# A change to a kernel

A Trainium2 kernel in raw Bass. Each change is traced through the code before it is run; then its result is given, and at the end why.

## The inputs

From the reference program:

~~~python
kernel_name = 'mk_perceiver_d2_seqx_r8_5f9300'
~~~

The reference program's inputs, by name, type and shape:

~~~text
x: float32 [2, 128, 256]
ctx_2048: float32 [2, 2048, 256]
L0_xattn_Wq: float32 [256, 256]
L0_xattn_Wk: float32 [256, 256]
L0_xattn_Wv: float32 [256, 256]
L0_attn_w_q: float32 [256, 2048]
L0_attn_b_q: float32 [2048]
L0_attn_w_k: float32 [256, 2048]
L0_attn_b_k: float32 [2048]
L0_attn_w_v: float32 [256, 2048]
L0_attn_b_v: float32 [2048]
L0_attn_w_o: float32 [2048, 256]
L0_attn_b_o: float32 [256]
L0_ffn_w1: float32 [682, 256]
L0_ffn_w3: float32 [682, 256]
L0_ffn_w2: float32 [256, 682]
L1_xattn_decay: float32 []
L1_xattn_W_in: float32 [256, 256]
L1_xattn_b_in: float32 [256]
L1_xattn_W_out: float32 [256, 256]
L1_xattn_b_out: float32 [256]
L1_xattn_gamma: float32 [256]
L1_xattn_beta: float32 [256]
L1_attn_W_mem: float32 [256, 288]
L1_attn_conv_k: float32 [4, 1, 288]
L1_attn_W_q: float32 [256, 512]
L1_attn_theta: float32 [1, 1, 32, 8, 8]
L1_attn_decay_slopes: float32 [28]
L1_attn_anchor_slopes: float32 [4]
L1_attn_score_scale: float32 [32]
L1_attn_W_re: float32 [32, 8, 48]
L1_attn_W_im: float32 [32, 8, 48]
L1_attn_norm_scale: float32 [1, 1, 32, 8]
L1_attn_W_out: float32 [768, 256]
L1_ffn_gate_w: float32 [16, 256]
L1_ffn_expert_gate_up: float32 [16, 352, 256]
L1_ffn_expert_down: float32 [16, 256, 176]
L1_ffn_shared_gate_up: float32 [1408, 256]
L1_ffn_shared_down: float32 [256, 704]
L1_ffn_shared_gate_vec: float32 [1, 256]
~~~

## The kernel

This version passes the check below. Parts that the changes do not touch are left out, as marked.

~~~python
from contextlib import ExitStack
import math
import concourse.bass as bass
from concourse import mybir
F32 = mybir.dt.float32
F16 = mybir.dt.float16
F32R = mybir.dt.float32r
U32 = mybir.dt.uint32
ALU = mybir.AluOpType
ACT = mybir.ActivationFunctionType
AX_X = mybir.AxisListType.X
P = 128
B, L, D = 2, 128, 256
KT = D // P
M = 2048
MB = M // P
NB = B * MB
XH, XD = 32, 8
GROUPS = XH // 4
SUBS = 4
ACC_BANKS = (7, 5)
CTX_SLOTS = V_SLOTS = P_SLOTS = 4
VP = 34
AH, AD = 16, 128
HID, HT_FFN = 682, 6
FCHUNK = HT_FFN * D // 4
CK, CH, CM = 32, 8, 8
NF = CK * CH * CM
FT = NF // P
CONV = 4
SW = 48
E, TOPK, EI = 16, 4, 176
SHARED = 4
UNITS = E + SHARED
ORDER = tuple(range(E, UNITS)) + tuple(range(E))
DT = 28
TWO_PI = 2.0 * math.pi
ARENA = 9792
ROUND_MAGIC = 1.5 * 2.0 ** 23
def build_program(nc, io):
    ctx = ExitStack()
    with ctx:
        sems = {}
        def sem(name):
            if name not in sems:
                sems[name] = ctx.enter_context(nc.semaphore(name))
            return sems[name]
        def sb(name, shape, dt=F32):
            return ctx.enter_context(nc.sbuf_tensor("sb_" + name, shape, dt))
        ps = ctx.enter_context(nc.psum_tensor("ps", [P, 8, 512], F32))
# ... lines 51 to 98 left out
        def cut(start, n):
            return arena[:, start:start + n]
        halves = sb("halves", [P, 4096], F32R)
        wkv_half = halves[:, 0:2048].rearrange("p (c k n) -> p c k n", c=2, k=KT)
        ctx_half = halves[:, 2048:3072].rearrange("p (s c k m) -> p s c k m", s=2, c=2, k=KT)
        HALF_PRODUCTS = ((0, 0), (1, 0), (0, 1))
        o = 0
        ctxT = cut(o, 4 * 256).rearrange("p (s k m) -> p s k m", s=4, k=KT); o += 1024
        kraw = cut(o, 512).rearrange("p (s n) -> p s n", s=2); o += 512
        kms = cut(o, 64).rearrange("p (s n) -> p s n", s=2); o += 64
# ... lines 109 to 156 left out
        LN_OF = {"xattn": 0, "attn": 1, "ffn": 2, "summary": 3, "summary2": 4, "phase": 5, "moe": 6}
        WARM = {0: 20, 1: 24, 2: 24, 5: 75, 6: 24}
        @block.sync
        def _(sp):
            sp.dma_start(x[:], io["x"].rearrange("b l d -> l b d")).then_inc(sem("x_loaded"), 16)
            sp.dma_start(id32[:], io["id32"]).then_inc(sem("x_loaded"), 16)
            sp.dma_start(ctxT[:, 0], io["ctx"][0]).then_inc(sem("ctx_loaded0"), 16)
            sp.dma_start(w_xq, io["w_xq"]).then_inc(sem("wq_loaded"), 16)
            sp.dma_start(decay[:], io["decay"]).then_inc(sem("decay_loaded"), 16)
            sp.dma_start(ctxT[:, 1], io["ctx"][1]).then_inc(sem("ctx_loaded1"), 16)
            sp.dma_start(id16[:], io["id16"]).then_inc(sem("id16_loaded"), 16)
            for s in range(2, CTX_SLOTS):
                sp.dma_start(ctxT[:, s], io["ctx"][s]).then_inc(sem(f"ctx_loaded{s}"), 16)
            rest = list(loads)
            for m in range(CTX_SLOTS, NB):
                sp.wait_ge(sem("ctx_weighted"), m - CTX_SLOTS + 1)
                sp.dma_start(ctxT[:, m % CTX_SLOTS], io["ctx"][m]).then_inc(sem(f"ctx_loaded{m % CTX_SLOTS}"), 16)
                if rest:
                    name, dst, src = rest.pop(0)
                    sp.dma_start(dst, src).then_inc(sem(name), 16)
            sp.wait_ge(sem("ctx_weighted"), NB)
            sp.wait_ge(sem("geo_summed"), 4)
            sp.dma_start(w_q4[:], io["w_q4"]).then_inc(sem("late_loaded"), 16)
            sp.wait_ge(sem("scores_done"), 2 * NB)
            sp.dma_start(w_ri[:], io["w_ri"]).then_inc(sem("w_ri_loaded"), 16)
            sp.dma_start(w_out2, io["w_out2"]).then_inc(sem("late_loaded"), 16)
# ... lines 183 to 225 left out
        Y_BANKS = (0, 7, 1)
# ... lines 227 to 229 left out
        H = cut(0, B * UNITS * EI).rearrange("p (b n) -> p b n", b=B)
        HT = cut(7040, 4 * 512).rearrange("p (s t b n) -> p s t b n", s=4, t=2, b=B)
# ... lines 232 to 243 left out
        def layer_norm(dve, k, add=None, src=x, normed=True, apart=False):
            def normalise(b):
                dve.wait_ge(sem("ln_rstd"), B * k + b + 1)
                nc.vector.tensor_scalar(xn[:, b], src[:, b], mv[:, b, 0:1], rstd[:, b:b + 1], ALU.subtract,
                                        ALU.mult).then_inc(sem("ln_normed"), 1)
# ... lines 249 to 255 left out
            if not normed:
                dve.wait_ge(sem("ln_stats"), B * (k + 1))
            for b in range(B if normed and not apart else 0):
                normalise(b)
        def ln_copy(dve, n, bank):
            dve.wait_ge(sem("ln_transposed"), n + 1)
            nc.vector.tensor_copy(xnT[:, :, :, 3:], ps[:, bank].rearrange("p (k b l) -> p k b l", k=KT, b=B)
                                  ).then_inc(sem("xnT_ready"), 1)
        def split_x(dve, half, bank, name):
            t = ps[:, bank].rearrange("p (k n) -> p k n", k=KT)
            high = half[:, 0] if half.dtype == F16 else half[:, 0].bitcast(F32)
            nc.vector.tensor_copy(half[:, 0], t).then_inc(sem(name + "_high"), 1)
            dve.wait_ge(sem(name + "_high"), 1)
            nc.vector.tensor_tensor(half[:, 1], t, high, ALU.subtract).then_inc(sem(name + "_low"), 1)
        def ln_rstd(act, k, batch=None):
            for b in range(B) if batch is None else (batch,):
                act.wait_ge(sem("ln_stats"), B * k + b + 1)
                nc.scalar.activation(lnv[:, b:b + 1], mv[:, b, 1:2], ACT.Ln, bias=1e-5).then_inc(sem("ln_log"), 1)
                act.wait_ge(sem("ln_log"), B * k + b + 1)
                nc.scalar.activation(rstd[:, b:b + 1], lnv[:, b:b + 1], ACT.Exp, scale=-0.5).then_inc(sem("ln_rstd"), 1)
        def keep_warm(n, bank):
            o = ones[:].bitcast(F16)
            for _ in range(n):
                nc.tensor.matmul(ps[:, bank, 0:256], o[:, 0:P], o, start=True, stop=True)
        def ln_transpose(pe, k, bank):
            if k == LN_OF["attn"]:
                pe.wait_ge(sem("heads_taken"), 1)
                keep_warm(WARM[k], 7)
            elif k != LN_OF["xattn"]:
                keep_warm(WARM[k], 0)
            for b in range(B):
                pe.wait_ge(sem("ln_normed"), B * (k - (k > LN_OF["summary2"])) + b + 1)
                for kt in range(KT):
                    i = nc.tensor.transpose(ps[:, bank, (kt * B + b) * P:(kt * B + b + 1) * P],
                                            xn[:, b, kt * P:(kt + 1) * P], id32[:])
            i.then_inc(sem("ln_transposed"), 1)
        steps = [0]
        def step(dve, ins):
            steps[0] += 1
            ins.then_inc(sem("dve_step"), 1)
            dve.wait_ge(sem("dve_step"), steps[0])
        def tensor_attention(pe):
            T = nc.tensor
            ln_transpose(pe, LN_OF["attn"], 7)
            pe.wait_ge(sem("w_attn"), loaded["w_attn"])
            def project_values(g):
                pe.wait_ge(sem("wv_low"), g + 1)
                if g:
                    pe.wait_ge(sem("v_copied"), g)
                for b in range(B):
                    for n, (c, d) in enumerate(HALF_PRODUCTS):
                        for kt in range(KT):
                            ins = T.matmul(ps[:, 2, b * 256:b * 256 + 256], xa_half[:, c, kt, b * P:b * P + P],
                                           wv_half[:, d, kt], start=(n + kt == 0), stop=(n == 2 and kt == KT - 1))
                ins.then_inc(sem("v_projected"), 1)
            for i in range(AH + 4):
                if i < AH:
# ... lines 313 to 315 left out
                    for w in range(2):
                        for n, (c, d) in enumerate(HALF_PRODUCTS):
                            if i == w == 0 and n != 1:
                                pe.wait_ge(sem(("xa_high", None, "xa_low")[n]), 1)
                            for kt in range(KT):
                                ins = T.matmul(ps[:, i % 2, w * 256:w * 256 + 256], qk_half[:, i % 2, c, w, kt],
                                               xa_half[:, d, kt], start=(n + kt == 0), stop=(n == 2 and kt == KT - 1))
                    ins.then_inc(sem("qk_projected"), 1)
                if i < AH and i % 2 == 0:
                    project_values(i // 2)
                h = i - 1
# ... lines 327 to 375 left out
        def output_head(pe, h):
            pe.wait_ge(sem("o_taken"), h + 1)
            for b in range(B):
                ins = nc.tensor.matmul(ps[:, 6 + b, 0:D], oT_at[:, h, b * P:b * P + P], w_o[:, h],
                                       start=(h == 0), stop=(h == AH - 1))
                if h == AH - 1:
                    ins.then_inc(sem("attn_out"), 1)
        def head_weights(i):
            return w_qkv[:, 0:2, :, i * AD:(i + 1) * AD]
        def head_high(act, i):
            if i >= 2:
                act.wait_ge(sem("qk_projected"), i - 1)
            for w in range(2):
                nc.scalar.copy(qk_half[:, i % 2, 0, w], head_weights(i)[:, w]).then_inc(sem("qk_high"), 1)
        def value_weights(g):
            return w_qkv[:, 2, :, g * 256:(g + 1) * 256]
        def values_high(act, g):
            if g:
                act.wait_ge(sem("v_projected"), g)
            nc.scalar.copy(wv_half[:, 0], value_weights(g)).then_inc(sem("wv_high"), 1)
        def pool_attention(pool):
            def head_low(i):
                pool.wait_ge(sem("qk_high"), 2 * (i + 1))
                for w in range(2):
                    ins = nc.gpsimd.tensor_tensor(qk_half[:, i % 2, 1, w], head_weights(i)[:, w],
                                                  qk_half[:, i % 2, 0, w].bitcast(F32), ALU.subtract)
                ins.then_inc(sem("qk_low"), 1)
            def values_low(g):
                pool.wait_ge(sem("wv_high"), g + 1)
                nc.gpsimd.tensor_tensor(wv_half[:, 1], value_weights(g), wv_half[:, 0].bitcast(F32), ALU.subtract
                                        ).then_inc(sem("wv_low"), 1)
# ... lines 407 to 413 left out
        def scalar_attention(act):
            act.wait_ge(sem("w_attn"), loaded["w_attn"])
            act.wait_ge(sem("kv_projected"), NB)
            ln_rstd(act, LN_OF["attn"], 0)
            head_high(act, 0)
# ... lines 419 to 432 left out
            def take_values(g):
                act.wait_ge(sem("v_projected"), g + 1)
                if g >= 4:
                    act.wait_ge(sem("o_summed"), 2 * g - 6)
                nc.scalar.copy(v_at[:, g % 4].rearrange("p b n -> p (b n)"), ps[:, 2]).then_inc(sem("v_copied"), 1)
            for i in range(AH + 2):
                if i < AH and i % 2 == 0:
                    take_values(i // 2)
                h = i - 1
# ... lines 442 to 450 left out
                if 0 <= h < AH:
                    act.wait_ge(sem("p_turned"), h + 1)
                    if h >= 2:
                        act.wait_ge(sem("o_summed"), h - 1)
                    nc.scalar.copy(pT_at[:, h % 2], ps[:, 4, 0:256].rearrange("p (b n) -> p b n", b=B)
                                   ).then_inc(sem("pT_taken"), 1)
                if i + 2 < AH:
# ... lines 458 to 460 left out
        def vector_attention(dve, add_previous):
            V = nc.vector
# ... lines 463 to 467 left out
            def ternary(w, s):
                n = slice(s * FCHUNK, (s + 1) * FCHUNK)
                if w + s:
                    dve.wait_ge(sem("ffn_ternary"), 4 * w + s)
                step(dve, V.tensor_scalar(below, w_ffn[:, w, n], fsc[:, w + 9:w + 10], None, ALU.is_lt))
                V.scalar_tensor_tensor(w_tern[w][:, n], w_ffn[:, w, n], fsc[:, w + 6:w + 7], below, ALU.is_gt,
                                       ALU.subtract).then_inc(sem("ffn_ternary"), 1)
            for i in range(AH + 3):
# ... lines 476 to 505 left out
                if i == 1:
                    dve.wait_ge(sem("ctx_weighted"), NB)
                    dve.wait_ge(sem("geo_summed"), 4)
                    V.tensor_reduce(gsum[:], gsums[:], AX_X, ALU.add).then_inc(sem("u_ready"), 1)
# ... lines 510 to 536 left out
            def add(b):
                dve.wait_ge(sem("attn_out"), b + 1)
                step(dve, V.tensor_tensor(x[:, b], x[:, b], ps[:, 6 + b, 0:D], ALU.add))
            return add
        def tensor_ffn(pe):
            T = nc.tensor
            ln_transpose(pe, LN_OF["ffn"], 0)
            pe.wait_ge(sem("ffn_ternary"), 12)
            for j in range(HT_FFN + 2):
# ... lines 546 to 557 left out
                if t >= 0:
                    pe.wait_ge(sem("g_split"), t + 1)
                    pe.wait_ge(sem("w2_ready"), 1)
                    for b in range(B):
                        for c in range(2):
                            i = T.matmul(ps[:, 5 + b, 0:D], g_half[:, t % 4, c, b * P:b * P + P],
                                         w2_tern[:, t * D:(t + 1) * D], start=(t + c == 0), stop=(t == HT_FFN - 1 and c == 1))
                    i.then_inc(sem("g_used"), 1)
        def scalar_ffn(act):
# ... lines 567 to 569 left out
            act.wait_ge(sem("ffn_ternary"), 12)
            nc.scalar.copy(w2_tern, w_tern[2]).then_inc(sem("w2_ready"), 1)
            for j in range(HT_FFN + 1):
                if j < HT_FFN:
# ... lines 574 to 579 left out
                if t >= 0:
                    act.wait_ge(sem("g_ready"), t + 1)
                    if t >= 4:
                        act.wait_ge(sem("g_used"), t - 3)
                    nc.scalar.copy(g_half[:, t % 4, 0], gT[:, t]).then_inc(sem("g_high"), 1)
        def vector_ffn(dve, add_previous):
            V = nc.vector
# ... lines 587 to 600 left out
            def add(b):
                step(dve, V.scalar_tensor_tensor(x[:, b], ps[:, 5 + b, 0:D], fsc[:, 5:6], x[:, b], ALU.mult, ALU.add))
            return add
        def vector_summary(dve, add_previous):
            V = nc.vector
            layer_norm(dve, LN_OF["summary"], add_previous)
            def add_summary(b):
                dve.wait_ge(sem("ln_normed"), B * LN_OF["summary"] + b + 1)
                step(dve, V.tensor_tensor(xn[:, b], xn[:, b], sumo[:, b], ALU.add))
            layer_norm(dve, LN_OF["summary2"], add_summary, xn, normed=False)
            def add(b):
                step(dve, V.scalar_tensor_tensor(xn[:, b], xn[:, b], mv[:, b, 0:1], vecs[:, 1], ALU.subtract, ALU.mult))
                dve.wait_ge(sem("ln_rstd"), B * LN_OF["summary2"] + b + 1)
                dve.wait_ge(sem("beta_added"), b + 1)
                step(dve, V.scalar_tensor_tensor(x[:, b], xn[:, b], rstd[:, b:b + 1], x[:, b], ALU.mult, ALU.add))
            return add
        def scalar_summary(act):
            nc.scalar.preload_act_table_set("natural_log_exp_and_others")
            ln_rstd(act, LN_OF["summary"])
            ln_rstd(act, LN_OF["summary2"])
        def tensor_phase(pe):
            T = nc.tensor
# ... lines 623 to 643 left out
            for j in range(FT + 2):
# ... lines 645 to 659 left out
                if t >= 0:
# ... lines 661 to 667 left out
                    if t == 4:
                        pe.wait_ge(sem("q4_taken"), 12)
                    if jj == 0 and kq >= 2:
                        pe.wait_ge(sem("y_scaled"), B * (kq - 1))
                    for b in range(B):
# ... lines 673 to 677 left out
            def turn_y(t):
                for u in range(2):
                    for b in range(B):
                        i = T.transpose(ps[:, Y_BANKS[t], (u * B + b) * P:(u * B + b + 1) * P],
                                        yv[:, b, (2 * t + u) * P:(2 * t + u + 1) * P], id32[:])
                i.then_inc(sem("y_turned"), 1)
            def sum_y(t):
                pe.wait_ge(sem("yT_taken"), t + 1)
                for b in range(B):
                    for u in range(2 * t, 2 * t + 2):
                        i = T.matmul(ps[:, 3 + b, 0:D], yT[:, u, b * P:b * P + P], w_out2[:, u], start=(u == 0), stop=(u == 5))
                    if t == 2:
                        i.then_inc(sem("phase_out"), 1)
# ... lines 691 to 701 left out
        def vector_phase(dve, add_previous):
            V = nc.vector
            layer_norm(dve, LN_OF["phase"], add_previous)
            ln_copy(dve, 3, 0)
            def turn(kq, b):
                return V.scalar_tensor_tensor(turns[:, kq % 2, b].rearrange("p (k m) -> p k m", m=CM),
                                              kv_z[:, b, kq * 64:kq * 64 + 64, None].to_broadcast([P, 64, CM]),
                                              1.0 / TWO_PI,
                                              theta[:, kq * 512:kq * 512 + 512].rearrange("p (k m) -> p k m", m=CM),
                                              ALU.mult, ALU.mult)
            def nearest(kq):
                s = kq % 2
                return V.tensor_scalar(frac[:, s], turns[:, s], ROUND_MAGIC, ROUND_MAGIC, ALU.add, ALU.subtract)
            def fraction(kq):
                s = kq % 2
                V.tensor_tensor(frac[:, s], turns[:, s], frac[:, s], ALU.subtract).then_inc(sem("frac_ready"), 1)
            def scale_y(kq, b):
                dve.wait_ge(sem("y_summed"), 4 * kq + 4)
                if kq >= 2:
                    dve.wait_ge(sem("y_gated"), B * (kq - 1))
                V.tensor_tensor(ysc[:, kq % 2, b], ps[:, 3 + 2 * (kq % 2) + b, 0:384].rearrange("p (k n) -> p k n", n=SW),
                                iden[:, b, kq * 8:kq * 8 + 8, None].to_broadcast([P, 8, SW]), ALU.mult
                                ).then_inc(sem("y_scaled"), 1)
            def take_y(t):
                dve.wait_ge(sem("y_turned"), t + 1)
                V.tensor_copy(yT[:, 2 * t:2 * t + 2], ps[:, Y_BANKS[t]].rearrange("p (u n) -> p u n", u=2)
                              ).then_inc(sem("yT_taken"), 1)
# ... lines 729 to 752 left out
            for j in range(FT):
# ... lines 754 to 762 left out
                if kq >= 2:
                    dve.wait_ge(sem("state_used"), 2 * j + 2)
                    V.tensor_tensor(pa[:, j % 3, 1, 0], pa[:, j % 3, 1, 0], pa[:, j % 3, 1, 1], ALU.add
                                    ).then_inc(sem("out_im"), 1)
                if kq < 2 and jj == 0:
                    dve.wait_ge(sem("cos_ready"), kq + 1)
                    for b in range(B):
                        i = turn(kq + 2, b)
                    step(dve, i)
                if kq < 2 and jj == 1:
                    nearest(kq + 2).then_inc(sem("nearest_ready"), 1)
                if kq and jj in (1, 3):
                    scale_y(kq - 1, jj // 2)
            for b in range(B):
# ... lines 777 to 784 left out
            def add(b):
                dve.wait_ge(sem("phase_out"), b + 1)
                step(dve, V.tensor_tensor(x[:, b], x[:, b], ps[:, 3 + b, 0:D], ALU.add))
            return add
        def scalar_phase(act):
# ... lines 790 to 805 left out
            def silu_y(kq):
                act.wait_ge(sem("y_scaled"), B * (kq + 1))
                if kq >= 2:
                    act.wait_ge(sem("y_gated"), B * (kq - 1))
                nc.scalar.activation(ysg[kq % 2], ysc[:, kq % 2, :, :, 24:48], ACT.Silu).then_inc(sem("y_silu"), 1)
            nc.scalar.preload_act_table_set("silu_and_others")
            def take_queries(kq):
                act.wait_ge(sem("q4_projected"), kq + 1)
                nc.scalar.copy(qf[kq][:, 0:2], ps[:, 3 + kq].rearrange("p (c n) -> p c n", c=2)).then_inc(sem("q4_taken"), 1)
                nc.scalar.activation(qf[kq][:, 2], ps[:, 3 + kq, 256:512], ACT.Copy, scale=-1.0).then_inc(sem("q4_taken"), 1)
                nc.scalar.copy(qf[kq][:, 3], ps[:, 3 + kq, 0:256]).then_inc(sem("q4_taken"), 1)
            waves(0)
            for kq in range(2):
# ... lines 819 to 828 left out
        def pool_phase(pool):
            G = nc.gpsimd
            def weigh(kq, c, made, weighted):
                pool.wait_ge(sem(made), kq + 1)
                if kq == 0:
                    pool.wait_ge(sem("pw_ready"), 1)
                r = cs[:, kq % 2, c].rearrange("p b (k n) -> p b k n", n=64)
                G.tensor_tensor(r, r, pw[:, :, kq * 8:kq * 8 + 8, None].to_broadcast([P, B, 8, 64]), ALU.mult
                                ).then_inc(sem(weighted), 1)
            def gate_y(kq):
                pool.wait_ge(sem("y_silu"), kq + 1)
                for b in range(B):
                    G.tensor_tensor(yv[:, b, kq * 192:kq * 192 + 192].rearrange("p (k n) -> p k n", n=24),
                                    ysc[:, kq % 2, b, :, 0:24], ysg[kq % 2][:, b], ALU.mult).then_inc(sem("y_gated"), 1)
            weigh(0, 1, "sin_ready", "im_weighted")
            for j in range(FT):
                kq, jj = j // 4, j % 4
                pool.wait_ge(sem("state_used"), 2 * j + 1)
                G.tensor_tensor(pa[:, j % 3, 0, 0], pa[:, j % 3, 0, 0], pa[:, j % 3, 0, 1], ALU.add
                                ).then_inc(sem("out_re"), 1)
                if jj == 2 and kq < 2:
                    pool.wait_ge(sem("nearest_ready"), kq + 1)
                    G.tensor_tensor(frac[:, kq % 2], turns[:, kq % 2], frac[:, kq % 2], ALU.subtract
                                    ).then_inc(sem("late_frac_ready"), 1)
                if jj == 0 and kq < 3:
                    weigh(kq + 1, 1, "sin_ready", "im_weighted")
                if jj == 1 and kq < 3:
                    weigh(kq + 1, 0, "cos_ready", "re_weighted")
                if jj == 3 and 1 <= kq < 3:
                    gate_y(kq - 1)
            gate_y(2)
        PAIRS = tuple(range(E * EI // P, DT, 2)) + tuple(range(0, E * EI // P, 2))
        def rows_of(t):
            return min(P, UNITS * EI - t * P)
        def units_of(n):
            last = PAIRS[n] + 1
            u = (last * P + rows_of(last) - 1) // EI
            return ORDER.index(u) + 1
        def unit_weights(k):
            u = ORDER[k]
            return w_gu[:, :, u * 2 * EI:(u + 1) * 2 * EI]
        def tensor_experts(pe):
            T = nc.tensor
# ... lines 872 to 881 left out
            def turn(n):
                pe.wait_ge(sem("h_ready"), B * units_of(n))
                if n >= 2:
                    pe.wait_ge(sem("HT_taken"), n - 1)
                for u in range(2):
                    t, w = PAIRS[n] + u, rows_of(PAIRS[n] + u)
                    for b in range(B):
                        i = T.transpose(ps[0:w, 6 + n % 2, (u * B + b) * P:(u * B + b + 1) * P],
                                        H[:, b, t * P:t * P + w], id32[:])
                i.then_inc(sem("H_turned"), 1)
            def down(n):
                pe.wait_ge(sem("HT_taken"), n + 1)
                if n == 0:
                    pe.wait_ge(sem("down_loaded"), 16)
                    pe.wait_ge(sem("logits_taken"), 1)
                for b in range(B):
                    for u in range(2):
                        t, w = PAIRS[n] + u, rows_of(PAIRS[n] + u)
                        i = T.matmul(ps[:, b, 0:D], HT[0:w, n % 4, u, b], w_down[0:w, t], start=(n + u == 0),
                                     stop=(n == DT // 2 - 1 and u == 1))
                    i.then_inc(sem("downed"), 1)
            for k in range(B * UNITS):
# ... lines 904 to 908 left out
                for n, (d, c) in enumerate(HALF_PRODUCTS):
                    if k == 0 and n != 1:
                        pe.wait_ge(sem(("xe_high", None, "xe_low")[n]), 1)
                    for kt in range(KT):
                        i = T.matmul(ps[:, 2 + k % 4, 0:2 * EI], xe_half[:, c, kt, b * P:b * P + P], gu_half[:, u % 2, d, kt],
                                     start=(n + kt == 0), stop=(n == 2 and kt == KT - 1))
                i.then_inc(sem("gu_projected"), 1)
                if b == B - 1:
                    while turned < DT // 2 and units_of(turned) <= u - 1:
                        turn(turned)
                        turned += 1
# ... lines 920 to 930 left out
        def unit_high(act, u):
            if u >= 2:
                act.wait_ge(sem("gu_projected"), B * (u - 1))
            nc.scalar.copy(gu_half[:, u % 2, 0], unit_weights(u)).then_inc(sem("gu_high"), 1)
        def pool_experts(pool):
            for u in range(UNITS):
                pool.wait_ge(sem("gu_high"), u + 1)
                nc.gpsimd.tensor_tensor(gu_half[:, u % 2, 1], unit_weights(u),
                                        gu_half[:, u % 2, 0].bitcast(F32), ALU.subtract).then_inc(sem("gu_low"), 1)
        def scalar_experts(act):
# ... lines 941 to 950 left out
            for k in range(B * UNITS):
# ... lines 952 to 955 left out
                if k % B == B - 1:
                    u = k // B
                    if u + 2 < UNITS:
                        unit_high(act, u + 2)
                    while evac < DT // 2 and units_of(evac) <= u - 1:
                        take_H(act, evac)
                        evac += 1
# ... lines 963 to 965 left out
        def take_H(act, n):
            act.wait_ge(sem("H_turned"), n + 1)
            if n >= 4:
                act.wait_ge(sem("downed"), B * (n - 3))
            if PAIRS[n] + 2 < DT:
                nc.scalar.copy(HT[:, n % 4].rearrange("p t b n -> p (t b n)"), ps[:, 6 + n % 2]).then_inc(sem("HT_taken"), 1)
            else:
                w = UNITS * EI - (DT - 1) * P
                nc.scalar.copy(HT[:, n % 4, 0].rearrange("p b n -> p (b n)"), ps[:, 6 + n % 2, 0:256]
                               ).then_inc(sem("HT_last"), 1)
                nc.scalar.copy(HT[0:w, n % 4, 1].rearrange("p b n -> p (b n)"), ps[0:w, 6 + n % 2, 256:512]
                               ).then_inc(sem("HT_taken"), 1)
        def vector_experts(dve, add_previous):
            V = nc.vector
# ... lines 980 to 992 left out
            def rank(b):
                step(dve, V.max(top[:, b], ex[:, b, 0:16]))
                step(dve, V.max_index(topi[:, b], top[:, b], ex[:, b, 0:16]))
# ... lines 996 to 1020 left out
        def tensor_rest(pe):
            for part in (tensor_attention, tensor_ffn, tensor_phase, tensor_experts):
                part(pe)
        def scalar_rest(act):
            for part in (scalar_attention, scalar_ffn, scalar_summary, scalar_phase, scalar_experts):
                part(act)
        def vector_rest(dve, add_context):
            add = add_context
            for part in (vector_attention, vector_ffn, vector_summary, vector_phase, vector_experts):
                add = part(dve, add)
        def pool_rest(pool):
            G = nc.gpsimd
# ... lines 1033 to 1049 left out
        def _(dve):
            V = nc.vector
# ... lines 1052 to 1060 left out
            def decay_rate():
                dve.wait_ge(sem("decay_exp"), 1)
                step(dve, V.tensor_scalar(dec[:, 1:2], dec[:, 0:1], 1.0, None, ALU.add))
                step(dve, V.reciprocal(dec[:, 2:3], dec[:, 1:2]))
            def decay_weights(t):
                first = geo[:, t * P - 1:t * P] if t else 0.0
                V.tensor_tensor_scan(geo[:, t * P:(t + 1) * P], dec[:, 2:3].to_broadcast([P, P]),
                                     ones[:, 0:1].to_broadcast([P, P]), first, ALU.mult, ALU.add
                                     ).then_inc(sem("geo_ready"), 1)
                dve.wait_ge(sem("geo_ready"), t + 1)
            def mean_squares_q(b):
                dve.wait_ge(sem("q_squared"), b + 1)
                V.tensor_reduce(qms[:, b], qsq[:, b].rearrange("p (h d) -> p h d", d=XD), AX_X, ALU.add
                                ).then_inc(sem("q_meansq"), 1)
            def norm_q(b):
                dve.wait_ge(sem("q_rstd"), b + 1)
                step(dve, V.tensor_tensor(xn[:, b].rearrange("p (h d) -> p h d", d=XD),
                                          qraw[:, b].rearrange("p (h d) -> p h d", d=XD),
                                          qrs[:, b, :, None].to_broadcast([P, XH, XD]), ALU.mult))
            def pack_q(b):
                qn = xn[:, b]
                pack = qpack[:, b].rearrange("p (h s r d) -> p h s r d", s=2, r=2, d=XD)
                qn3 = qn.rearrange("p (h d) -> p h d", d=XD)
                step(dve, V.tensor_copy(pack[:, :, 0, 0], qn3))
                step(dve, V.tensor_tensor(pack[:, :, 1, 0], qn3, pack[:, :, 0, 0], ALU.subtract))
                V.tensor_copy(pack[:, :, :, 1], pack[:, :, :, 0]).then_inc(sem("q_packed"), 1)
            def take_q(b):
                dve.wait_ge(sem("q_transposed"), b + 1)
                V.tensor_copy(qT_x[:, b], ps[:, 7].bitcast(F16).rearrange("p (g n) -> p g n", g=GROUPS)
                              ).then_inc(sem("q_ready"), 1)
            def take_k(t):
                dve.wait_ge(sem("kv_projected"), t + 1)
                V.tensor_copy(kraw[:, t % 2], ps[:, 7, 0:256]).then_inc(sem("k_taken"), 1)
            def take_v(t):
                if t >= V_SLOTS:
                    dve.wait_ge(sem("pv_done"), SUBS * (t - V_SLOTS + 1))
                for r in range(2):
                    i = V.tensor_copy(v_sb[:, t % V_SLOTS, :, 25 * r:25 * r + 8],
                                      ps[:, 7, 256 + 128 * r:384 + 128 * r].rearrange("p (h d) -> p h d", d=XD))
                i.then_inc(sem("kv_taken"), 1)
            def mean_squares(t):
                dve.wait_ge(sem("k_squared"), t + 1)
                V.tensor_reduce(kms[:, t % 2], ksq[:, t % 2].rearrange("p (h d) -> p h d", d=XD), AX_X, ALU.add
                                ).then_inc(sem("k_meansq"), 1)
# ... lines 1105 to 1113 left out
                pack = kpack[:, t % 2].rearrange("p (h s r d) -> p h s r d", s=2, r=2, d=XD)
                V.tensor_copy(pack[:, :, 0, 0], knb).then_inc(sem("k_high"), 1)
                dve.wait_ge(sem("k_high"), t + 1)
                V.tensor_tensor(pack[:, :, 0, 1], knb, pack[:, :, 0, 0], ALU.subtract).then_inc(sem("k_low"), 1)
                dve.wait_ge(sem("k_low"), t + 1)
                halves_of = kpack[:, t % 2].rearrange("p (h s c) -> p h s c", s=2, c=16)
                V.tensor_copy(halves_of[:, :, 1], halves_of[:, :, 0]).then_inc(sem("k_packed"), 1)
            def take_keys(t):
                dve.wait_ge(sem("k_transposed"), t + 1)
                if t >= 2:
                    dve.wait_ge(sem("scores_done"), 2 * (t - 1))
                V.tensor_copy(kT[:, t % 2], ps[:, 7 if t else 5].bitcast(F16).rearrange("p (g m) -> p g m", g=GROUPS)
                              ).then_inc(sem("k_ready"), 1)
            def take_acc(b):
                dve.wait_ge(sem("pv_done"), SUBS * MB * (b + 1))
                for c in range(2):
                    V.tensor_copy(accs[:, b, c * 256:(c + 1) * 256], ps[:, 6, c * 256:(c + 1) * 256]
                                  ).then_inc(sem("acc_taken"), 1)
            dve.wait_ge(sem("wkv_high"), 1)
            V.tensor_tensor(wkv_half[:, 1], w_xkv, wkv_half[:, 0].bitcast(F32), ALU.subtract).then_inc(sem("wkv_split"), 1)
            mean_squares_q(0)
            take_k(0)
            norm_q(0)
            mean_squares(0)
            pack_q(0)
            take_v(0)
            pack_keys(0)
            take_k(1)
            take_keys(0)
            take_v(1)
            mean_squares(1)
            pack_keys(1)
            decay_rate()
            decay_weights(0)
            decay_weights(1)
            for t in range(NB):
                if t + 2 < MB:
                    decay_weights(t + 2)
                if t + 2 < NB:
                    take_k(t + 2)
                    take_v(t + 2)
                    mean_squares(t + 2)
                if t == 6:
                    take_q(1)
                if t + 1 < NB:
                    take_keys(t + 1)
                if t == MB:
                    take_acc(0)
                if t + 2 < NB:
                    pack_keys(t + 2)
                if t == 1:
                    mean_squares_q(1)
                if MB <= t < MB + 4:
                    n = t - MB
                    V.tensor_reduce(gsums[:, n:n + 1], geo[:, n * 512:(n + 1) * 512], AX_X, ALU.add
                                    ).then_inc(sem("geo_summed"), 1)
            def add_context(b):
                if b == 1:
                    take_acc(1)
                dve.wait_ge(sem("acc_transposed"), b + 1)
                t = ps[:, ACC_BANKS[b]].rearrange("p (j g r c) -> p j g r c", j=4, g=4, r=2)
                step(dve, V.reciprocal(rden[:, b].rearrange("p (h o) -> p h o", o=1),
                                       ps[:, ACC_BANKS[b]].rearrange("p (h c) -> p h c", c=16)[:, :, 8:9]))
                rd = rden[:, b].rearrange("p (j g r) -> p j g r", j=4, g=4)
                heads = xn[:, b].rearrange("p (r g j d) -> p r j g d", r=2, g=4, j=4)
                for r in range(2):
                    i = V.tensor_tensor(heads[:, r], t[:, :, :, r, 0:8],
                                        rd[:, :, :, r, None].to_broadcast([P, 4, 4, XD]), ALU.mult)
                i.then_inc(sem("heads_taken"), 1)
                dve.wait_ge(sem("heads_taken"), b + 1)
                step(dve, V.tensor_tensor(x[:, b], x[:, b], xn[:, b], ALU.add))
            vector_rest(dve, add_context)
        @block.gpsimd
        def _(pool):
            G = nc.gpsimd
            def square_keys(t):
                pool.wait_ge(sem("k_taken"), t + 1)
                G.tensor_tensor(ksq[:, t % 2], kraw[:, t % 2], kraw[:, t % 2], ALU.mult).then_inc(sem("k_squared"), 1)
            def split_context(t):
                pool.wait_ge(sem(f"ctx_loaded{t % CTX_SLOTS}"), 16 * (t // CTX_SLOTS + 1))
                if t >= 2:
                    pool.wait_ge(sem("kv_projected"), t - 1)
                G.tensor_copy(ctx_half[:, t % 2, 0], ctxT[:, t % CTX_SLOTS]).then_inc(sem("ctx_high"), 1)
                pool.wait_ge(sem("ctx_high"), t + 1)
                G.tensor_tensor(ctx_half[:, t % 2, 1], ctxT[:, t % CTX_SLOTS], ctx_half[:, t % 2, 0].bitcast(F32),
                                ALU.subtract).then_inc(sem("ctx_split"), 1)
            def weigh_context(t):
                pool.wait_ge(sem("geo_ready"), min(t + 1, MB))
                g = geo[:, None, (t % MB) * P:(t % MB + 1) * P].to_broadcast([P, KT, P])
                if t % MB == 0:
                    G.tensor_tensor(uacc[:, t // MB], ctxT[:, t % CTX_SLOTS], g, ALU.mult).then_inc(sem("ctx_weighted"), 1)
                    return
                pool.wait_ge(sem("ctx_weighted"), t)
                G.tensor_tensor(gprod[:], ctxT[:, t % CTX_SLOTS], g, ALU.mult).then_inc(sem("ctx_weighed"), 1)
                pool.wait_ge(sem("ctx_weighed"), t - t // MB)
                G.tensor_tensor(uacc[:, t // MB], uacc[:, t // MB], gprod[:], ALU.add).then_inc(sem("ctx_weighted"), 1)
            def pack_q1():
                b = 1
                pool.wait_ge(sem("q_rstd"), 2)
                qn = xn[:, b]
                G.tensor_tensor(qn.rearrange("p (h d) -> p h d", d=XD), qraw[:, b].rearrange("p (h d) -> p h d", d=XD),
                                qrs[:, b, :, None].to_broadcast([P, XH, XD]), ALU.mult).then_inc(sem("q1_normed"), 1)
                pool.wait_ge(sem("q1_normed"), 1)
                pack = qpack[:, b].rearrange("p (h s r d) -> p h s r d", s=2, r=2, d=XD)
                qn1 = qn.rearrange("p (h d) -> p h d", d=XD)
                for r in range(2):
                    G.tensor_copy(pack[:, :, 0, r], qn1).then_inc(sem("q1_high"), 1)
                pool.wait_ge(sem("q1_high"), 2)
                for r in range(2):
                    i = G.tensor_tensor(pack[:, :, 1, r], qn1, pack[:, :, 0, r], ALU.subtract)
                i.then_inc(sem("q1_packed"), 1)
            split_context(0)
            split_context(1)
            split_context(2)
            square_keys(1)
            split_context(3)
            weigh_context(0)
            weigh_context(1)
            for t in range(2, NB):
                square_keys(t)
                if t + 2 < NB:
                    split_context(t + 2)
                weigh_context(t)
                if t == 4:
                    pack_q1()
            pool_rest(pool)
        @block.scalar
        def _(act):
            act.dma_start(w_xkv, io["w_xkv"]).then_inc(sem("wkv_loaded"), 16)
            nc.scalar.preload_act_table_set("natural_log_exp_and_others")
            ln_rstd(act, LN_OF["xattn"])
            act.wait_ge(sem("wkv_loaded"), 16)
            nc.scalar.copy(wkv_half[:, 0], w_xkv).then_inc(sem("wkv_high"), 1)
            act.wait_ge(sem("decay_loaded"), 16)
            nc.scalar.activation(dec[:, 0:1], decay[:], ACT.Exp, scale=-1.0).then_inc(sem("decay_exp"), 1)
            def take_queries(b):
                act.wait_ge(sem("q_projected"), b + 1)
                nc.scalar.activation(qsq[:, b], ps[:, 1 + b, 0:256], ACT.Square).then_inc(sem("q_squared"), 1)
                nc.scalar.copy(qraw[:, b], ps[:, 1 + b, 0:256]).then_inc(sem("q_copied"), 1)
            def q_rstd(b):
                act.wait_ge(sem("q_meansq"), b + 1)
                nc.scalar.activation(qrs[:, b], qms[:, b], ACT.Ln, bias=1e-6, scale=1.0 / XD).then_inc(sem("q_log"), 1)
                act.wait_ge(sem("q_log"), b + 1)
                if b == 0:
                    act.wait_ge(sem("q_copied"), 1)
                nc.scalar.activation(qrs[:, b], qrs[:, b], ACT.Exp, scale=-0.5).then_inc(sem("q_rstd"), 1)
            take_queries(0)
            q_rstd(0)
            act.wait_ge(sem("k_taken"), 1)
            nc.scalar.activation(ksq[:, 0], kraw[:, 0], ACT.Square).then_inc(sem("k_squared"), 1)
            take_queries(1)
            def key_rstd(t):
                act.wait_ge(sem("k_meansq"), t + 1)
                nc.scalar.activation(kln, kms[:, t % 2], ACT.Ln, bias=1e-6, scale=1.0 / XD).then_inc(sem("k_log"), 1)
                act.wait_ge(sem("k_log"), t + 1)
                nc.scalar.activation(krs[:, t % 2], kln, ACT.Exp, scale=-0.5).then_inc(sem("k_rstd"), 1)
            def exps(n):
                act.wait_ge(sem("scores_done"), n // 2 + 1)
                if n >= P_SLOTS:
                    act.wait_ge(sem("pv_done"), n - P_SLOTS + 1)
                bank = 2 * (n % 3)
                nc.scalar.activation(probs[:, n % P_SLOTS].rearrange("p a g n -> p a (g n)"), ps[:, bank:bank + 2],
                                     ACT.Exp, scale=XD ** -0.5).then_inc(sem("exp_done"), 1)
            key_rstd(0)
            act.wait_ge(sem("q_transposed"), 1)
            nc.scalar.copy(qT_x[:, 0], ps[:, 4].bitcast(F16).rearrange("p (g n) -> p g n", g=GROUPS)
                           ).then_inc(sem("q_ready"), 1)
            key_rstd(1)
            for t in range(NB):
                for c in range(SUBS):
                    exps(SUBS * t + c)
                    if c == 1 and t + 2 < NB:
                        key_rstd(t + 2)
                    if t == 2 and c == 0:
                        q_rstd(1)
            scalar_rest(act)
        @block.tensor
        def _(pe):
            T = nc.tensor
            def project(t):
                pe.wait_ge(sem("ctx_split"), t + 1)
                if t >= 1:
                    pe.wait_ge(sem("kv_taken"), t)
                if t >= 3:
                    pe.wait_ge(sem("k_ready"), t - 1)
                for n, (c, d) in enumerate(HALF_PRODUCTS):
                    if t == 0 and n != 1:
                        pe.wait_ge(sem(("wkv_high", None, "wkv_split")[n]), 1)
                    for kt in range(KT):
                        i = T.matmul(ps[:, 7], ctx_half[:, t % 2, c, kt], wkv_half[:, d, kt], start=(n + kt == 0),
                                     stop=(n == 2 and kt == KT - 1))
                i.then_inc(sem("kv_projected"), 1)
            def turn_keys(t):
                pe.wait_ge(sem("k_packed"), t + 1)
                if t >= 1:
                    pe.wait_ge(sem("kv_taken"), min(t + 2, NB))
                if t == 7:
                    pe.wait_ge(sem("q_ready"), 2)
                out = ps[:, 7 if t else 5].bitcast(F16)
                for g in range(GROUPS):
                    i = T.transpose(out[:, g * P:(g + 1) * P], kpack[:, t % 2, g * P:(g + 1) * P], id16[:])
                i.then_inc(sem("k_transposed"), 1)
            def turn_queries(b, bank):
                for g in range(GROUPS):
                    i = T.transpose(ps[:, bank].bitcast(F16)[:, g * P:(g + 1) * P], qpack[:, b, g * P:(g + 1) * P], id16[:])
                i.then_inc(sem("q_transposed"), 1)
            def scores(p):
                t, half = p // 2, p % 2
                pe.wait_ge(sem("k_ready"), t + 1)
                if p:
                    pe.wait_ge(sem("exp_done"), 2 * p - 1)
                for gg in range(4):
                    for j in range(4):
                        rows, n = slice(32 * j, 32 * j + 32), 2 * p + j // 2
                        i = T.matmul(ps[:, 2 * (n % 3) + j % 2, gg * P:(gg + 1) * P], kT[rows, t % 2, 4 * half + gg],
                                     qT_x[rows, t // MB, 4 * half + gg], start=True, stop=True)
                i.then_inc(sem("scores_done"), 1)
            def values(n):
                t, half = n // SUBS, n % SUBS // 2
                pe.wait_ge(sem("exp_done"), n + 1)
                head = slice(0, 9) if half == 0 else slice(9, VP)
                m = head.stop - head.start
                for a in range(2):
                    j = 2 * (n % 2) + a
                    for gg in range(4):
                        i = T.matmul(ps[32 * gg:32 * gg + m, 6, j * P:(j + 1) * P], v_sb[:, t % V_SLOTS, 4 * gg + j, head],
                                     probs[:, n % P_SLOTS, a, gg], start=False, stop=False, skip_group_check=True)
                i.then_inc(sem("pv_done"), 1)
            def turn_acc(b):
                for j in range(4):
                    if j % 2 == 0:
                        pe.wait_ge(sem("acc_taken"), 2 * b + j // 2 + 1)
                    i = T.transpose(ps[:, ACC_BANKS[b], j * P:(j + 1) * P], accs[:, b, j * P:(j + 1) * P], id32[:])
                i.then_inc(sem("acc_transposed"), 1)
            def open_acc():
                T.matmul(ps[:, 6], zer[:, 0:128], zer, start=True, stop=False, skip_group_check=True)
            pe.wait_ge(sem("ones_set"), 1)
            keep_warm(WARM[LN_OF["xattn"]], 0)
            pe.wait_ge(sem("x_loaded"), 32)
            ln_transpose(pe, LN_OF["xattn"], 0)
            pe.wait_ge(sem("xnT_ready"), 1)
            pe.wait_ge(sem("wq_loaded"), 16)
            for b in range(B):
                for kt in range(KT):
                    i = T.matmul(ps[:, 1 + b, 0:256], xnT[:, kt, b, 3:], w_xq[:, kt], start=(kt == 0), stop=(kt == KT - 1))
                i.then_inc(sem("q_projected"), 1)
                if b == 0:
                    project(0)
            pe.wait_ge(sem("zeros_set"), 1)
            open_acc()
            pe.wait_ge(sem("id16_loaded"), 16)
            pe.wait_ge(sem("q_packed"), 1)
# ... lines 1366 to 1369 left out
            pe.wait_ge(sem("q_copied"), 2)
            for t in range(NB):
                scores(2 * t)
                if t == 0:
# ... lines 1374 to 1381 left out
                if t == 6:
                    pe.wait_ge(sem("q1_packed"), 1)
                    pe.wait_ge(sem("kv_taken"), t + 3)
                    turn_queries(1, 7)
                if t + 1 < NB:
                    turn_keys(t + 1)
                else:
# ... lines 1389 to 1395 left out
                values(SUBS * t)
                if t != MB and t + 3 < NB:
                    project(t + 3)
            values(SUBS * NB - 3)
            values(SUBS * NB - 2)
            values(SUBS * NB - 1)
            turn_acc(1)
            tensor_rest(pe)
def layout(inputs):
    import numpy as np
    f = {k: np.asarray(v) for k, v in inputs.items()}
    A = {}
    def tiles(a):
        return a.reshape(-1, P, a.shape[-1]).transpose(1, 0, 2)
    def rows(a):
        return np.broadcast_to(a.reshape(1, -1), (P, a.size))
    def padded(a, n):
        return np.concatenate([a, np.zeros((n - a.shape[0],) + a.shape[1:], a.dtype)])
    A["x"] = f["x"]
    c = f["ctx_2048"][:, ::-1].reshape(B, MB, P, KT, P)
    A["ctx"] = c.transpose(0, 1, 4, 3, 2).reshape(NB, P, KT, P)
    A["w_xq"] = tiles(f["L0_xattn_Wq"].T)
    kv = np.concatenate([f["L0_xattn_Wk"], f["L0_xattn_Wv"]])
# ... lines 1419 to 1461 left out
def kernel(**inputs):
    import concourse.bacc as bacc
    from concourse.bass_utils import run_bass_kernel_spmd
    nc = bacc.Bacc("TRN2", target_bir_lowering=False, num_devices=1)
    io, arrays = {}, {}
    for name, a in layout(inputs).items():
        arrays[f"in_{name}"] = a
        io[name] = nc.dram_tensor(f"in_{name}", a.shape, mybir.dt.from_np(a.dtype), kind="ExternalInput").ap()
    io["out"] = nc.dram_tensor("out", (B, L, D), F32, kind="ExternalOutput").ap()
    build_program(nc, io)
    return run_bass_kernel_spmd(nc, [arrays], core_ids=[0]).results[0]["out"]
~~~

## The check

Each version is built for the chip and then run in the instruction-level simulator with its race detector on. The run must end, and the outputs must be finite and agree with the reference within bounds. A version can fail by a data race, a semaphore race, a deadlock, NaN or inf, wrong values, a read of memory that it has not written, or a refusal by the build. The simulator fills memory that was never written with NaN and refuses most reads of bytes that still belong to an earlier tile.

## Change 1, to the kernel above

~~~diff
--- before.py
+++ after.py
@@ -1191,9 +1191,10 @@
                 G.tensor_tensor(ksq[:, t % 2], kraw[:, t % 2], kraw[:, t % 2], ALU.mult).then_inc(sem("k_squared"), 1)
             def split_context(t):
                 pool.wait_ge(sem(f"ctx_loaded{t % CTX_SLOTS}"), 16 * (t // CTX_SLOTS + 1))
-                if t >= 2:
-                    pool.wait_ge(sem("kv_projected"), t - 1)
-                G.tensor_copy(ctx_half[:, t % 2, 0], ctxT[:, t % CTX_SLOTS]).then_inc(sem("ctx_high"), 1)
+                if t < 4:
+                    if t >= 2:
+                        pool.wait_ge(sem("kv_projected"), t - 1)
+                    G.tensor_copy(ctx_half[:, t % 2, 0], ctxT[:, t % CTX_SLOTS]).then_inc(sem("ctx_high"), 1)
                 pool.wait_ge(sem("ctx_high"), t + 1)
                 G.tensor_tensor(ctx_half[:, t % 2, 1], ctxT[:, t % CTX_SLOTS], ctx_half[:, t % 2, 0].bitcast(F32),
                                 ALU.subtract).then_inc(sem("ctx_split"), 1)
@@ -1267,6 +1268,10 @@
                 nc.scalar.activation(kln, kms[:, t % 2], ACT.Ln, bias=1e-6, scale=1.0 / XD).then_inc(sem("k_log"), 1)
                 act.wait_ge(sem("k_log"), t + 1)
                 nc.scalar.activation(krs[:, t % 2], kln, ACT.Exp, scale=-0.5).then_inc(sem("k_rstd"), 1)
+            def split_high(t):
+                act.wait_ge(sem(f"ctx_loaded{t % CTX_SLOTS}"), 16 * (t // CTX_SLOTS + 1))
+                act.wait_ge(sem("kv_projected"), t - 1)
+                nc.scalar.copy(ctx_half[:, t % 2, 0], ctxT[:, t % CTX_SLOTS]).then_inc(sem("ctx_high"), 1)
             def exps(n):
                 act.wait_ge(sem("scores_done"), n // 2 + 1)
                 if n >= P_SLOTS:
@@ -1282,6 +1287,8 @@
             for t in range(NB):
                 for c in range(SUBS):
                     exps(SUBS * t + c)
+                    if c == 0 and 4 <= t + 3 < NB:
+                        split_high(t + 3)
                     if c == 1 and t + 2 < NB:
                         key_rstd(t + 2)
                     if t == 2 and c == 0:
~~~

### Trace

1. The hunks, in order.
 - `split_context`: the `kv_projected` wait and the `ctx_half[:, t % 2, 0]` copy on GpSimd now run only for t < 4. The `ctx_high` wait and the subtract stay for every t.
 - New `split_high(t)` on ScalarE: waits `ctx_loaded{t % 4}` and `kv_projected` >= t-1, copies `ctxT[:, t % 4]` to `ctx_half[:, t % 2, 0]`, increments `ctx_high`.
 - Scalar main loop: after `exps(4t)` (c == 0), `split_high(t + 3)` when 4 <= t+3 < NB.

2. Coverage. MB = 2048/128 = 16 and NB = 32. ScalarE calls run for t = 1..28, giving tiles 4..31. GpSimd calls `split_context` on tiles 0..3 explicitly and t+2 for t = 2..29, giving 4..31. Each tile therefore gets exactly one high copy and one `ctx_high` increment, and the total is 32, matching the last wait `ctx_high` >= 32.

3. Can ScalarE's first increment stand in for GpSimd's fourth? `ctx_high` now has two incrementing engines. If tile 4's increment landed before tile 3's copy finished, GpSimd's wait for 4 would pass early. `split_high(4)` waits `kv_projected` >= 3, that is tiles 0..2, which does not by itself cover tile 3. But it follows `exps(4)`, which waits `scores_done` >= 3, so `scores(2)` at PE trip t=1. PE trip t=0 ends with `project(3)`, which waits `ctx_split` >= 4. That increment belongs to the subtract of tile 3, issued after the `ctx_high` >= 4 wait. The Trainium skill's TensorE page says matmuls start and complete in program order, so `scores_done` = 3 follows `project(3)`. The handover is ordered; from tile 4 onward all increments come from ScalarE, whose queue is strict FIFO.

4. Overwriting the high slot. Tile u writes slot u % 2, last used by tile u-2. Readers of it are the subtract of tile u-2 and `project(u-2)`. ScalarE waits `kv_projected` >= u-1, meaning projects 0..u-2 have finished, and `project(u-2)` itself waited `ctx_split` >= u-1. Numbers: u=4 needs 3 (projects 0,1,2; slot 0 last used by tile 2); u=17 needs 16; u=31 needs 30 (slot 1, tile 29). Both readers are closed.

5. Overwriting the low slot. The removed wait went with the GpSimd copy, but the subtract also writes `ctx_half[:, t % 2, 1]`, read by `project(t-2)`. For t >= 4 GpSimd waits `ctx_high` >= t+1, which only ScalarE's copy of tile t supplies, and that copy was issued after `kv_projected` >= t-1. The order is transitive through `ctx_high`.

6. Does the matmul see the high half? For `ctx_half`, `project(t)` waits only `ctx_split` >= t+1. That comes from the subtract, issued after `ctx_high` >= t+1, after ScalarE's copy completed. The chain ScalarE, GpSimd, TensorE is complete.

7. The new read of `ctxT`. SP reloads slot m % 4 after `ctx_weighted` >= m-3, that is `weigh_context(m-4)`. On GpSimd, `split_context(m-4)` with its `ctx_high` >= m-3 wait comes earlier than that weigh. So ScalarE's read of tile m-4 has finished before the reload. For tile 4, reload 8 needs `ctx_weighted` >= 5, and `weigh_context(4)` comes two trips after `split_context(4)`. On the load side: tile 4 waits `ctx_loaded0` >= 32, tile 31 waits `ctx_loaded3` >= 128. These equal 16 per load with one load in flight per slot, as the next is held by the same weigh, so no partial increments mix.

8. Deadlock: what does ScalarE wait on at trip t, c=0? For tile t+3: SP's load waits `ctx_weighted` >= t, so `weigh_context(t-1)` in GpSimd trip t-1. That trip's `split_context(t+1)` needs ScalarE's `split_high(t+1)`, from ScalarE trip t-2. Its `square_keys(t-1)` needs `k_taken` >= t, DVE trip t-3; `geo_ready` >= t also comes from DVE trip t-3. Nothing here needs ScalarE trip t. First call: t=1, load 4 needs `weigh_context(0)`, which needs `split_context(3)` (`kv_projected` >= 2) and `geo_ready` >= 1, produced before the DVE loop after `pack_keys(1)`; `key_rstd(1)` precedes the ScalarE loop.

9. Does ScalarE's next item close a cycle? `key_rstd(t+2)` at c=1 needs `mean_squares(t+2)`, hence `square_keys(t+2)` in GpSimd trip t+2. Trip t+1 comes before it and holds `split_context(t+3)`, which needs `split_high(t+3)`. That call sits at c=0, one quarter ahead of `key_rstd(t+2)` in ScalarE order. At t=1: `split_high(4)`, then `key_rstd(3)`. The placement is just early enough and breaks the cycle. At t=0, tile 3 is still GpSimd's own.

10. TensorE side. `project(t+3)` at PE trip t needs `split_high(t+3)`, after `exps(4t)`: `scores_done` >= 2t+1, issued at the start of PE trip t, and `pv_done` >= 4t-3, given by `values(4t-4)` at the end of trip t-1. Both precede `project(t+3)`. At t = MB `project(19)` sits in lines left out (1374 to 1381 or 1389 to 1395). Those follow the printed `scores(2 * t)` if it is in trip 16, and then the same ordering holds; the exact place is unseen. Last: t=28, tile 31, `project(31)` after `scores(56)`.

11. `pack_q1` in GpSimd trip 4 waits `q_rstd` >= 2, given by ScalarE trip 2 after `split_high(5)`. Tile 5's load needs `weigh_context(1)`, before the GpSimd loop. DVE's `mean_squares_q(1)` in trip 1 needs `pack_keys(3)`, so `key_rstd(3)` at ScalarE trip 1, behind `split_high(4)` only. Parts of `pack_keys` are left out, but no cycle appears.

12. Legality and values. `nc.scalar.copy(wkv_half[:, 0], w_xkv)` already writes a slice of the same F32R tensor `halves` on ScalarE. The operand here is SBUF to SBUF with shape [128, 2, 128] on both sides. The skill's ScalarE page says copy is in every table set, so the Exp/Ln set is undisturbed. Should the engines round F32R differently, the subtract takes the stored high half and the low half absorbs it. Neighbours on ScalarE use `probs`, `kln`, `krs` and `qrs`; none overlap `ctx_half`.

13. Later reuse of `halves`: `scalar_attention` waits `kv_projected` >= NB first, and the last `split_high` comes earlier on ScalarE.

14. Weighing. No fault was found. The riskiest access is the two-engine `ctx_high` with ScalarE's write of `ctx_half[:, 0, 0]` for tile 4; `project(3)` ahead of `scores(2)` and `act.wait_ge(sem("kv_projected"), t - 1)` close it. The forecast is a pass, with the unseen place of `project(19)` the remaining doubt.

Verdict before the run: it passes the check (chance of passing: 90 in 100).

### Result

The version passed the check. It also gave the right result on a Trainium2 chip.

## Why change 1 passed

A near version deadlocked:

~~~text
DeadlockException: Deadlock detected!
simulate(): machine quiescent with 9 timeline(s) still parked — deadlock:
  Core 0: PL waits for ACT, ACT waits for DVE, DVE waits for PL.
  Core 0: PL is stuck at I-1617 (TensorTensor, kernel.py:1199): ctx_high (Sem215) is 4 and must be >= 5. ACT I-2163 (TensorCopy, kernel.py:1274) would add 1, but comes 7 instructions after I-2152, where ACT is stuck; 27 more instructions would add to it.
  Core 0: ACT is stuck at I-2152 (Activation, kernel.py:1268): k_meansq (Sem144) is 3 and must be >= 4. DVE I-260 (TensorReduce, kernel.py:1103) would add 1, but DVE is stuck at it; 28 more instructions would add to it.
[cut]
~~~

From that version to this one:

~~~diff
--- before.py
+++ after.py
@@ -1288,5 +1288,5 @@
                 for c in range(SUBS):
                     exps(SUBS * t + c)
-                    if c == 3 and 4 <= t + 3 < NB:
+                    if c == 0 and 4 <= t + 3 < NB:
                         split_high(t + 3)
                     if c == 1 and t + 2 < NB:
~~~

The easiest place to break was the order of two calls on ScalarE. The move makes GpSimd's `split_context` for tiles 4 to 31 wait for a ScalarE copy, while ScalarE's `key_rstd(t + 2)` already depends on GpSimd.

That older dependence runs through `k_meansq`, DVE's `mean_squares(t + 2)`, `k_squared`, and `square_keys(t + 2)` in GpSimd trip t+2. Trip t+1 comes earlier in GpSimd's program and holds `split_context(t + 3)`, which waits for `split_high(t + 3)`. So ScalarE must issue `split_high(t + 3)` before `key_rstd(t + 2)`. The line `if c == 0 and 4 <= t + 3 < NB:` does that.

The near version had `c == 3`. Its message shows t = 1. ACT is stuck in `key_rstd(3)` with `k_meansq` at 3, needing 4. DVE is stuck at the `mean_squares(3)` reduce. PL is stuck at the tile-4 subtract with `ctx_high` at 4, needing 5. The ACT copy I-2163 that would add 1 comes behind the stuck I-2152.

The rule comes from the code and the message: an engine cannot reach an increment placed behind a wait that depends on it.

The shared `ctx_high` is also ordered: `exps(4)` waits for three score increments, and `project(3)` precedes `scores(2)` on TensorE, after `ctx_split` reached 4.

The trace in hindsight. The forecast was right. Step 9 decided it: it named the cycle that the near version ran into, with the right calls at t = 1. Step 3 closed the handover of `ctx_high`.

Two wordings are false, neither bearing on the outcome. Step 11, "behind `split_high(4)` only": in ScalarE trip 1, `exps(4)` and `exps(5)` also come before `key_rstd(3)`. Step 13, "waits `kv_projected` >= NB first": the first wait in `scalar_attention` is on `w_attn`; `kv_projected` is second.

Steps 10 and 11 rested partly on left-out lines: the place of `project(19)` and part of `pack_keys`. Step 3 also assumes an unprinted `scores(1)`. The result settles that these hid no failure in the simulator, and the chip run gave the right result.

To carry over. When a producer moves to another engine, follow what that engine's next waits need, and check that the moved instruction is issued before any wait that depends on its consumer's later work.
